# A change to a kernel

A Trainium2 kernel in raw Bass. Each change is traced through the code before it is run; then its result is given, and at the end why.

## The inputs

From the reference program:

~~~python
kernel_name = 'mk_cond_resid_d2_seqx_r4_ebd33e'
_drawn_inputs = setup_inputs
def setup_inputs(seed: int=0):
    np.random.seed(seed)
    _w = jnp.asarray
    def _rec_inputs():
        import jax
        import jax.numpy as jnp
        _rk = jax.random.key(seed)
        x = 7.22e-05 + 1 * jax.random.normal(jax.random.fold_in(_rk, 1), (8, 512, 256), jnp.float32)
        _lenS = 512 - jax.random.randint(jax.random.fold_in(_rk, 7), (8,), 0, max(1, 512 // 4) + 1, jnp.int32)
        _lenS2 = 512 - jax.random.randint(jax.random.fold_in(_rk, 8), (8,), 0, max(1, 512 // 4) + 1, jnp.int32)
        cond_8 = jax.random.uniform(jax.random.fold_in(_rk, 11), (8, 8), jnp.float32, 0.0, 0.999837)
        return (x, cond_8)
    x, cond_8 = _rec_inputs()
    def _L0_cond_setup():
        import jax, jax.numpy as jnp
        import numpy as np
        key = jax.random.key(seed)
        k1, k2, k3, k4, k5 = jax.random.split(key, 5)
        B, N, T, O, G = (32, 64, 256, 256, 8)
        x = jax.random.normal(k1, (B, N, T), dtype=jnp.float32)
        y = jax.random.uniform(k2, (B, G), dtype=jnp.float32)
        weight = jax.random.normal(k3, (G, O, T), dtype=jnp.float32) * (1.0 / np.sqrt(T))
        mask = jax.random.uniform(k4, (O, T), dtype=jnp.float32)
        bias = jax.random.normal(k5, (O,), dtype=jnp.float32)
        return {'x': x, 'y': y, 'weight': weight, 'mask': mask, 'bias': bias}
    _L0_cond_all = _L0_cond_setup()
    _L0_cond_in = {k: v for k, v in _L0_cond_all.items() if k in ('weight', 'mask', 'bias')}
    del _L0_cond_all
    def _L1_cond_setup():
        import jax, jax.numpy as jnp
        import numpy as np
        R = 16
        ALPHA = 32.0
        SCALING = ALPHA / R
        key = jax.random.key(seed)
        ks = jax.random.split(key, 6)
        B, T, C, O, E = (16, 375, 256, 256, 8)
        x = jax.random.normal(ks[0], (B, T, C), dtype=jnp.float32)
        w = jax.random.uniform(ks[1], (B, E), dtype=jnp.float32)
        W_base = jax.random.normal(ks[2], (O, C), dtype=jnp.float32) * 0.02
        b_base = jax.random.normal(ks[3], (O,), dtype=jnp.float32) * 0.02
        As = jax.random.normal(ks[4], (E, R, C), dtype=jnp.float32) * 0.02
        Bs = jax.random.normal(ks[5], (E, O, R), dtype=jnp.float32) * 0.02
        return {'x': x, 'w': w, 'W_base': W_base, 'b_base': b_base, 'As': As, 'Bs': Bs}
    _L1_cond_all = _L1_cond_setup()
    _L1_cond_in = {k: v for k, v in _L1_cond_all.items() if k in ('W_base', 'b_base', 'As', 'Bs')}
    del _L1_cond_all
    return {'x': x, 'cond_8': cond_8, 'L0_cond_weight': _L0_cond_in['weight'], 'L0_cond_mask': _L0_cond_in['mask'], 'L0_cond_bias': _L0_cond_in['bias'], 'L1_cond_W_base': _L1_cond_in['W_base'], 'L1_cond_b_base': _L1_cond_in['b_base'], 'L1_cond_As': _L1_cond_in['As'], 'L1_cond_Bs': _L1_cond_in['Bs']}
def setup_inputs(seed=0):
    import zlib
    import numpy as np
    out = dict(_drawn_inputs(seed))
    spreads = {}
    factors = {'L1_cond_b_base': 5.545}
    for name, (base, spread) in spreads.items():
        noise = np.random.default_rng([zlib.crc32(name.encode()), seed]).standard_normal(out[name].shape)
        drawn = base * np.exp(spread * noise) if base else spread * noise
        out[name] = jnp.asarray(drawn.astype(out[name].dtype))
    for name, factor in factors.items():
        out[name] = (out[name] * factor).astype(out[name].dtype)
    return out
~~~

## The kernel

This version passes the check below.

~~~python
import concourse.bass as bass
from concourse import mybir
from contextlib import ExitStack
def conditional_residual_kernel(nc: bass.Bass, head: bass.AP, rest: bass.AP, packs: bass.AP, factors_A: bass.AP,
                                factors_B: bass.AP,
                                base: bass.AP, rows: bass.AP, xT: bass.AP, outT: bass.AP):
    f32 = mybir.dt.float32
    f32r = mybir.dt.float32r
    bf16 = mybir.dt.bfloat16
    ALU = mybir.AluOpType
    ACT = mybir.ActivationFunctionType
    P = 128
    NB, _, XW = xT.shape
    NT = 2
    TOK = XW // NT
    C = base.shape[1] // NT
    H = P
    NG = 8
    TB = P // NG
    KQ = 2
    TQ = KQ * TB
    NQ = C // TQ
    MIXW = P
    EXPW = KQ * C
    PACKW = EXPW + NT * TQ
    SCALING = 32.0 / 16
    EARLY = 6
    LEAD = 4
    XBUF = 4
    W1BUF = 4
    WARM = 28
    assert packs.shape == (NQ - 1, P, PACKW)
    OB0, OB1, OA, OBT = NB, NB + NT, NB + 2 * NT, NB + 2 * NT + C
    cut = MIXW + C
    with ExitStack() as ctx:
        def sb(name, shape, dt=f32):
            return ctx.enter_context(nc.sbuf_tensor(name, shape, dt))
        def pb(name, shape):
            return ctx.enter_context(nc.psum_tensor(name, shape, f32))
        def sem(name):
            return ctx.enter_context(nc.semaphore(name))
        packs_sb = sb("packs_sb", [P, MIXW + NQ * PACKW])
        mix = packs_sb[:, 0:MIXW]
        def pack(q):
            at = MIXW + q * PACKW
            return (packs_sb[:, at:at + EXPW].rearrange("p (k c) -> p k c", k=KQ),
                    packs_sb[:, at + EXPW:at + PACKW].rearrange("p (j t) -> p j t", j=NT))
        lora_sb = sb("lora_sb", [P, OBT + C])
        cond_er = lora_sb[:, 0:NB]
        bias0 = lora_sb[:, OB0:OB0 + NT]
        bias1 = lora_sb[:, OB1:OB1 + NT]
        A_er = lora_sb[:, OA:OA + C]
        B_er = lora_sb[:, OBT:OBT + C]
        base_sb = sb("base_sb", [P, NT, C])
        rows_sb = sb("rows_sb", [P, NT + 1, C])
        base_rows = rows_sb[:, 0:NT, :]
        bias0_row = rows_sb[:, NT, :]
        x_sb = sb("x_sb", [P, NB, NT, TOK])
        warm = sb("warm", [P, 128], bf16)
        ident = sb("ident", [P, P])
        row_products = sb("row_products", [P, C])
        A_bias0 = sb("A_bias0", [P, 1])
        base_bias0 = sb("base_bias0", [P, NT])
        bias_sum = sb("bias_sum", [P, NT])
        fixed_bias = sb("fixed_bias", [P, NT])
        low_bias = sb("low_bias", [P, NB])
        bias_sb = sb("bias_sb", [P, NT, NB])
        B_hi = sb("B_hi", [P, C], f32r)
        B_lo = sb("B_lo", [P, C], f32r)
        A_hi = sb("A_hi", [P, NB, C], f32r)
        A_lo = sb("A_lo", [P, NB, C], f32r)
        W1 = sb("W1", [P, W1BUF, NT, C])
        W1_hi = sb("W1_hi", [P, W1BUF, NT, C], f32r)
        W1_lo = sb("W1_lo", [P, W1BUF, NT, C], f32r)
        W0 = sb("W0", [P, NB, NT, C])
        W0_hi = sb("W0_hi", [P, 2, NT, C], f32r)
        W0_lo = sb("W0_lo", [P, 2, NT, C], f32r)
        M_hi = sb("M_hi", [P, 2, NT, C], f32r)
        M_lo = sb("M_lo", [P, 2, NT, C], f32r)
        def diagonal(b):
            return W0[:, b].rearrange("p j (k c) -> p (j k) c", k=NT)[:, 0:2 * NT:NT + 1, :]
        x_hi = sb("x_hi", [P, XBUF, NT, TOK], f32r)
        x_lo = sb("x_lo", [P, XBUF, NT, TOK], f32r)
        out_sb = sb("out_sb", [P, 2, NT, TOK])
        ps_out = [pb(f"ps_out{i}", [P, TOK]) for i in range(2 * NT)]
        ps_merge = [pb(f"ps_merge{i}", [P, NT, C]) for i in range(2)]
        ps_lora = [pb(f"ps_lora{i}", [P, NT, C]) for i in range(2)]
        ps_mix = ps_out
        ps_last = ps_lora[0][:, 0, :]
        ps_bias = ps_lora[1][:, 0, 0:NT * NB].rearrange("p (j b) -> p j b", j=NT)
        mix_in, lora_arrived, base_in, rows_in = sem("mix_in"), sem("lora_arrived"), sem("base_in"), sem("rows_in")
        B_arrived = sem("B_arrived")
        pack_in = [sem(f"pack_in{q}") for q in range(NQ)]
        x_in = [sem(f"x_in{b}") for b in range(NB)]
        warm_set, ident_zero, ident_done = sem("warm_set"), sem("ident_zero"), sem("ident_done")
        base_done, dots_done, low_done, fixed_done = sem("base_done"), sem("dots_done"), sem("low_done"), sem("fixed_done")
        bias_mm, bias_done, bhi_done, blo_done = sem("bias_mm"), sem("bias_done"), sem("bhi_done"), sem("blo_done")
        ahi_done, alo_done = sem("ahi_done"), sem("alo_done")
        lora_mm, w1_done, w1hi_done, w1lo_done = sem("lora_mm"), sem("w1_done"), sem("w1hi_done"), sem("w1lo_done")
        mix_mm, w0_done, w0hi_done, w0lo_done = sem("mix_mm"), sem("w0_done"), sem("w0hi_done"), sem("w0lo_done")
        ramp_hi, ramp_first, ramp_lo = sem("ramp_hi"), sem("ramp_first"), sem("ramp_lo")
        eye_first, eye_second, eye_done = sem("eye_first"), sem("eye_second"), sem("eye_done")
        merge_mm, mhi_done, mlo_done = sem("merge_mm"), sem("mhi_done"), sem("mlo_done")
        xhi_done, xlo_done = sem("xhi_done"), sem("xlo_done")
        apply_mm = sem("apply_mm")
        out_done = [sem(f"out_done{j}") for j in range(NT)]
        last_done = sem("last_done")
        stored = [[sem(f"stored{i}{j}") for j in range(NT)] for i in range(2)]
        block = ctx.enter_context(nc.Block())
        @block.sync
        def _(sp):
            sp.dma_start(lora_sb[:, 0:OBT], factors_A).then_inc(lora_arrived, 16)
            sp.dma_start(packs_sb[:, 0:cut], head).then_inc(mix_in, 16)
            for q in (1, 2, 4, 6, 7):
                at = MIXW + q * PACKW
                sp.dma_start(packs_sb[:, at:at + PACKW], packs[q - 1]).then_inc(pack_in[q], 16)
            for b in range(NB):
                sp.dma_start(x_sb[:, b], xT[b].rearrange("p (j n) -> p j n", j=NT)).then_inc(x_in[b], 16)
                if b == 0:
                    sp.dma_start(rows_sb[:, :, :], rows.rearrange("p (j c) -> p j c", j=NT + 1)).then_inc(rows_in, 16)
            for b in range(NB):
                for j in range(NT):
                    if b < NB - 1 or j < NT - 1:
                        sp.wait_ge(out_done[j], b + 1)
                        sp.dma_start(outT[b, j], out_sb[:, b % 2, j, :]).then_inc(stored[b % 2][j], 16)
            sp.wait_ge(last_done, 1)
            sp.dma_start(outT[NB - 1, 1, :, 0:TOK // 2],
                         out_sb[:, 1, 1, 0:TOK // 2]).then_inc(stored[1][1], 16)
            sp.wait_ge(out_done[1], NB)
            sp.dma_start(outT[NB - 1, 1, :, TOK // 2:TOK],
                         out_sb[:, 1, 1, TOK // 2:TOK]).then_inc(stored[1][1], 16)
            for i in range(2):
                for j in range(NT):
                    sp.wait_ge(stored[i][j], 16 * (NB // 2 + (i == 1 and j == 1)))
        @block.gpsimd
        def _(pool):
            pool.memset(ident[:, :], 0.0).then_inc(ident_zero, 1)
            pool.wait_ge(ident_zero, 1)
            pool.affine_select(out=ident[:, :], in_=ident[:, :], compare_op=ALU.not_equal, fill=1.0,
                               base=0, pattern=[[-1, P]], channel_multiplier=1).then_inc(ident_done, 1)
            pool.wait_ge(ident_done, 1)
            pool.wait_ge(base_in, 16)
            for j in range(NT):
                diag = base_sb[:, j, j * P:(j + 1) * P]
                pool.tensor_tensor(diag, diag, ident[:, :], ALU.add).then_inc(base_done, 1)
            def w1_lo(b):
                pool.wait_ge(w1hi_done, b + 1)
                if b >= W1BUF:
                    pool.wait_ge(merge_mm, b - W1BUF + 1)
                pool.tensor_tensor(W1_lo[:, b % W1BUF], W1[:, b % W1BUF], W1_hi[:, b % W1BUF].bitcast(f32),
                                   ALU.subtract).then_inc(w1lo_done, 1)
            def w0_lo(b):
                pool.wait_ge(w0hi_done, b - 1)
                pool.wait_ge(merge_mm, b - 1)
                pool.tensor_tensor(W0_lo[:, b % 2], W0[:, b], W0_hi[:, b % 2].bitcast(f32),
                                   ALU.subtract).then_inc(w0lo_done, 1)
            def eye(b):
                pool.tensor_tensor(diagonal(b), diagonal(b), ident[:, :].unsqueeze(1).to_broadcast([P, NT, P]),
                                   ALU.add).then_inc(eye_done, 1)
            w1_lo(0)
            pool.wait_ge(w0_done, NQ // 2)
            pool.tensor_tensor(W0[:, 0:2, 0, 0:H], W0[:, 0:2, 0, 0:H], ident[:, :].unsqueeze(1).to_broadcast([P, 2, P]),
                               ALU.add).then_inc(eye_first, 1)
            w1_lo(1)
            pool.wait_ge(ramp_hi, 1)
            pool.tensor_tensor(W0_lo[:, :, :, 0:H], W0[:, 0:2, :, 0:H], W0_hi[:, :, :, 0:H].bitcast(f32),
                               ALU.subtract).then_inc(ramp_first, 1)
            w1_lo(2)
            pool.wait_ge(w0_done, NQ)
            pool.wait_ge(xlo_done, 1)
            eye(2)
            for b in range(NB):
                if b + 2 < NB:
                    w0_lo(b + 2)
                if b + 3 < NB:
                    eye(b + 3)
                    w1_lo(b + 3)
        @block.scalar
        def _(act):
            def a_hi(b):
                nc.scalar.activation(A_hi[:, b], A_er, ACT.Copy,
                                     scale=cond_er[:, b:b + 1]).then_inc(ahi_done, 1)
            def w1_hi(b):
                act.wait_ge(w1_done, b + 1)
                if b >= W1BUF:
                    act.wait_ge(merge_mm, b - W1BUF + 1)
                nc.scalar.activation(W1_hi[:, b % W1BUF], W1[:, b % W1BUF], ACT.Copy).then_inc(w1hi_done, 1)
            def w0_hi(b):
                act.wait_ge(eye_done, b - 1)
                act.wait_ge(merge_mm, b - 1)
                nc.scalar.activation(W0_hi[:, b % 2], W0[:, b], ACT.Copy).then_inc(w0hi_done, 1)
            def m_hi(b):
                act.wait_ge(merge_mm, b + 1)
                if b >= 2:
                    act.wait_ge(apply_mm, 2 * (b - 1))
                nc.scalar.activation(M_hi[:, b % 2], ps_merge[b % 2][:, :, :], ACT.Copy).then_inc(mhi_done, 1)
            def split_x_hi(b):
                act.wait_ge(x_in[b], 16)
                if b >= XBUF:
                    act.wait_ge(apply_mm, 2 * (b - XBUF + 1))
                nc.scalar.activation(x_hi[:, b % XBUF], x_sb[:, b], ACT.Copy).then_inc(xhi_done, 1)
            def out0(b):
                act.wait_ge(apply_mm, 2 * b + 1)
                if b == 0:
                    act.wait_ge(bias_done, 1)
                if b >= 2:
                    act.wait_ge(stored[b % 2][0], 16 * (b // 2))
                nc.scalar.activation(out_sb[:, b % 2, 0, :], ps_out[b % 2 * NT][:, :], ACT.Identity,
                                     bias=bias_sb[:, 0, b:b + 1]).then_inc(out_done[0], 1)
            act.dma_start(lora_sb[:, OBT:OBT + C], factors_B).then_inc(B_arrived, 16)
            act.dma_start(packs_sb[:, cut:MIXW + PACKW], rest).then_inc(pack_in[0], 16)
            act.dma_start(base_sb[:, :, :], base.rearrange("p (j o) -> p j o", j=NT)).then_inc(base_in, 16)
            for q in (3, 5):
                at = MIXW + q * PACKW
                act.dma_start(packs_sb[:, at:at + PACKW], packs[q - 1]).then_inc(pack_in[q], 16)
            act.wait_ge(lora_arrived, 16)
            a_hi(0)
            for b in range(1, EARLY):
                a_hi(b)
            w1_hi(0)
            w1_hi(1)
            act.wait_ge(eye_first, 1)
            nc.scalar.activation(W0_hi[:, 0:2, :, 0:H], W0[:, 0:2, :, 0:H], ACT.Copy).then_inc(ramp_hi, 1)
            w1_hi(2)
            split_x_hi(0)
            for b in range(2):
                act.wait_ge(eye_second, 1)
                nc.scalar.activation(W0_hi[:, b, :, H:C], W0[:, b, :, H:C], ACT.Copy).then_inc(ramp_hi, 1)
            w1_hi(3)
            m_hi(0)
            split_x_hi(1)
            w0_hi(2)
            for b in range(NB):
                if b + 1 < NB:
                    m_hi(b + 1)
                if EARLY <= b + 5 < NB:
                    a_hi(b + 5)
                if b + 2 < NB:
                    split_x_hi(b + 2)
                out0(b)
                if 4 <= b + 3 < NB:
                    w1_hi(b + 3)
                if b + 3 < NB:
                    w0_hi(b + 3)
            b = NB - 1
            act.wait_ge(apply_mm, 2 * b + 2)
            act.wait_ge(stored[b % 2][1], 16 * (b // 2))
            nc.scalar.activation(out_sb[:, b % 2, 1, 0:TOK // 2], ps_out[b % 2 * NT + 1][:, 0:TOK // 2], ACT.Identity,
                                 bias=bias_sb[:, 1, b:b + 1]).then_inc(last_done, 1)
        @block.vector
        def _(dve):
            nc.vector.memset(warm[:, :], 0.0).then_inc(warm_set, 1)
            def a_lo(b):
                dve.wait_ge(ahi_done, b + 1)
                nc.vector.scalar_tensor_tensor(out=A_lo[:, b], in0=A_er, scalar=cond_er[:, b:b + 1],
                                               in1=A_hi[:, b].bitcast(f32),
                                               op0=ALU.mult, op1=ALU.subtract).then_inc(alo_done, 1)
            def w1(b):
                dve.wait_ge(lora_mm, b + 1)
                if b >= W1BUF:
                    dve.wait_ge(w1lo_done, b - W1BUF + 1)
                nc.vector.tensor_tensor(W1[:, b % W1BUF], ps_lora[b % 2][:, :, :], base_sb[:, :, :],
                                        ALU.add).then_inc(w1_done, 1)
            def w0(q):
                dve.wait_ge(mix_mm, q + 1)
                dve.wait_ge(pack_in[q], 16)
                ts = slice(q * TQ, (q + 1) * TQ)
                nc.vector.tensor_tensor(
                    W0[:, :, :, ts].rearrange("p b j t -> p j b t"),
                    ps_mix[q % 4][:, :].rearrange("p (j b t) -> p j b t", j=NT, t=TQ),
                    pack(q)[1].unsqueeze(2).to_broadcast([P, NT, NB, TQ]),
                    ALU.mult).then_inc(w0_done, 1)
            def split_x_lo(b):
                dve.wait_ge(xhi_done, b + 1)
                if b >= XBUF:
                    dve.wait_ge(apply_mm, 2 * (b - XBUF + 1))
                nc.vector.tensor_tensor(x_lo[:, b % XBUF], x_sb[:, b], x_hi[:, b % XBUF].bitcast(f32),
                                        ALU.subtract).then_inc(xlo_done, 1)
            def m_lo(b):
                dve.wait_ge(mhi_done, b + 1)
                if b >= 2:
                    dve.wait_ge(apply_mm, 2 * (b - 1))
                nc.vector.tensor_tensor(M_lo[:, b % 2], ps_merge[b % 2][:, :, :], M_hi[:, b % 2].bitcast(f32),
                                        ALU.subtract).then_inc(mlo_done, 1)
            def out1(b):
                dve.wait_ge(apply_mm, 2 * b + 2)
                if b >= 2:
                    dve.wait_ge(stored[b % 2][1], 16 * (b // 2))
                nc.vector.tensor_scalar(out_sb[:, b % 2, 1, :], ps_out[b % 2 * NT + 1][:, :],
                                        bias_sb[:, 1, b:b + 1], None, ALU.add).then_inc(out_done[1], 1)
            def dot(row, out):
                return nc.vector.tensor_tensor_reduce(out=row_products[:, :], in0=row, in1=bias0_row, scale=1.0,
                                                      scalar=0.0, op0=ALU.mult, op1=ALU.add, accum_out=out)
            def ramp_low(b):
                dve.wait_ge(ramp_hi, b + 2)
                nc.vector.tensor_tensor(W0_lo[:, b, :, H:C], W0[:, b, :, H:C], W0_hi[:, b, :, H:C].bitcast(f32),
                                        ALU.subtract).then_inc(ramp_lo, 1)
            dve.wait_ge(B_arrived, 16)
            nc.vector.tensor_scalar(B_hi[:, :], B_er, SCALING, None, ALU.mult).then_inc(bhi_done, 1)
            dve.wait_ge(bhi_done, 1)
            nc.vector.scalar_tensor_tensor(out=B_lo[:, :], in0=B_er, scalar=SCALING, in1=B_hi[:, :].bitcast(f32),
                                           op0=ALU.mult, op1=ALU.subtract).then_inc(blo_done, 1)
            dve.wait_ge(lora_arrived, 16)
            for b in range(LEAD + 1):
                a_lo(b)
            w0(0)
            w0(1)
            dve.wait_ge(base_done, NT)
            w1(0)
            w0(2)
            w1(1)
            w0(3)
            w0(4)
            w1(2)
            w0(5)
            w0(6)
            w1(3)
            w0(7)
            dve.wait_ge(w0_done, NQ)
            nc.vector.tensor_tensor(W0[:, 0:2, 1, H:C], W0[:, 0:2, 1, H:C], ident[:, :].unsqueeze(1).to_broadcast([P, 2, P]),
                                    ALU.add).then_inc(eye_second, 1)
            ramp_low(0)
            ramp_low(1)
            split_x_lo(0)
            m_lo(0)
            dve.wait_ge(rows_in, 16)
            dot(A_er, A_bias0[:, :]).then_inc(dots_done, 1)
            dve.wait_ge(dots_done, 1)
            nc.vector.tensor_scalar(low_bias[:, :], cond_er, A_bias0[:, :], SCALING,
                                    ALU.mult, ALU.mult).then_inc(low_done, 1)
            m_lo(1)
            split_x_lo(1)
            for j in range(NT):
                dve.wait_ge(dots_done, 1 + j)
                dot(base_rows[:, j, :], base_bias0[:, j:j + 1]).then_inc(dots_done, 1)
            nc.vector.tensor_tensor(bias_sum[:, :], bias0, bias1, ALU.add).then_inc(fixed_done, 1)
            dve.wait_ge(fixed_done, 1)
            dve.wait_ge(dots_done, 1 + NT)
            nc.vector.tensor_tensor(fixed_bias[:, :], bias_sum[:, :], base_bias0[:, :], ALU.add).then_inc(fixed_done, 1)
            dve.wait_ge(fixed_done, 2)
            dve.wait_ge(bias_mm, 1)
            for j in range(NT):
                last = nc.vector.tensor_scalar(bias_sb[:, j, :], ps_bias[:, j, :], fixed_bias[:, j:j + 1], None, ALU.add)
            last.then_inc(bias_done, 1)
            dve.wait_ge(bias_done, 1)
            for b in range(1, NB):
                out1(b - 1)
                if b + 4 < NB:
                    a_lo(b + 4)
                if b + 3 < NB:
                    w1(b + 3)
                if b + 1 < NB:
                    split_x_lo(b + 1)
                    m_lo(b + 1)
            b = NB - 1
            dve.wait_ge(apply_mm, 2 * b + 3)
            dve.wait_ge(stored[b % 2][1], 16 * (b // 2))
            nc.vector.tensor_scalar(out_sb[:, b % 2, 1, TOK // 2:TOK], ps_last,
                                    bias_sb[:, 1, b:b + 1], None, ALU.add).then_inc(out_done[1], 1)
        @block.tensor
        def _(pe):
            def product(out, terms, lo_ready=None, mid_ready=None):
                for n, (hi_l, _, hi_r, _) in enumerate(terms):
                    nc.tensor.matmul(out, hi_l, hi_r, start=(n == 0), stop=False)
                if mid_ready is not None:
                    pe.wait_ge(*mid_ready)
                for hi_l, _, _, lo_r in terms:
                    nc.tensor.matmul(out, hi_l, lo_r, start=False, stop=False)
                if lo_ready is not None:
                    pe.wait_ge(*lo_ready)
                for n, (_, lo_l, hi_r, _) in enumerate(terms):
                    mm = nc.tensor.matmul(out, lo_l, hi_r, start=False, stop=(n == len(terms) - 1))
                return mm
            def lora(b):
                pe.wait_ge(ahi_done, b + 1)
                if b == 0:
                    pe.wait_ge(bhi_done, 1)
                if b >= 2:
                    pe.wait_ge(w1_done, b - 1)
                if b == 5:
                    pe.wait_ge(bias_done, 1)
                for j in range(NT):
                    cols = slice(j * P, (j + 1) * P)
                    mm = product(ps_lora[b % 2][:, j, :],
                                 [(A_hi[:, b, cols], A_lo[:, b, cols], B_hi[:, :], B_lo[:, :])],
                                 lo_ready=(alo_done, b + 1),
                                 mid_ready=(blo_done, 1) if b == 0 and j == 0 else None)
                mm.then_inc(lora_mm, 1)
            def mixed(q):
                if q == 0:
                    pe.wait_ge(mix_in, 16)
                else:
                    pe.wait_ge(pack_in[q], 16)
                if q >= 4:
                    pe.wait_ge(w0_done, q - 3)
                dst = ps_mix[q % 4][:, :].rearrange("p (j b k t) -> p j b k t", j=NT, k=KQ, t=TB)
                for k in range(KQ):
                    if q == 0 and k == 1:
                        pe.wait_ge(pack_in[0], 16)
                    for j in range(NT):
                        mm = nc.tensor.matmul(dst[:, j, :, k, :], pack(q)[0][:, k, j * P:(j + 1) * P], mix,
                                              start=True, stop=True)
                mm.then_inc(mix_mm, 1)
            def merge_half(b, i, lo_ready):
                rows = slice(i * P, (i + 1) * P)
                return product(ps_merge[b % 2][:, i, :],
                               [(W0_hi[:, b % 2, j, rows], W0_lo[:, b % 2, j, rows],
                                 W1_hi[:, b % W1BUF, j], W1_lo[:, b % W1BUF, j]) for j in range(NT)], lo_ready)
            def merge(b):
                pe.wait_ge(w0hi_done, b - 1)
                pe.wait_ge(w1lo_done, b + 1)
                pe.wait_ge(mlo_done, b - 1)
                for i in range(NT):
                    mm = merge_half(b, i, (w0lo_done, b - 1))
                mm.then_inc(merge_mm, 1)
            def apply(b):
                pe.wait_ge(mhi_done, b + 1)
                pe.wait_ge(xlo_done, b + 1)
                m_lo_ready = (mlo_done, b + 1)
                for i in range(NT):
                    if b >= 2:
                        pe.wait_ge(out_done[i], b - 1)
                    cols = slice(i * P, (i + 1) * P)
                    whole = b < NB - 1 or i < NT - 1
                    for n in [slice(0, TOK)] if whole else [slice(0, TOK // 2), slice(TOK // 2, TOK)]:
                        bank = ps_out[b % 2 * NT + i][:, n] if n.start == 0 else ps_last
                        product(bank, [(M_hi[:, b % 2, j, cols], M_lo[:, b % 2, j, cols],
                                        x_hi[:, b % XBUF, j, n], x_lo[:, b % XBUF, j, n]) for j in range(NT)],
                                m_lo_ready).then_inc(apply_mm, 1)
            pe.wait_ge(warm_set, 1)
            for _ in range(WARM):
                nc.tensor.matmul(ps_merge[0][:, 0, 0:P], warm[:, :], warm[:, :], start=True, stop=True)
            lora(0)
            lora(1)
            for q in range(4):
                mixed(q)
            lora(2)
            mixed(4)
            mixed(5)
            lora(3)
            mixed(6)
            mixed(7)
            for b in range(2):
                pe.wait_ge(ramp_hi, 1)
                pe.wait_ge(w1lo_done, b + 1)
                merge_half(b, 0, (ramp_first, 1))
            lora(4)
            for b in range(2):
                pe.wait_ge(ramp_hi, 2 + b)
                merge_half(b, 1, (ramp_lo, 1 + b)).then_inc(merge_mm, 1)
            pe.wait_ge(w0_done, NQ)
            apply(0)
            pe.wait_ge(w1_done, 4)
            pe.wait_ge(low_done, 1)
            for i in range(NT):
                mm = nc.tensor.matmul(ps_bias[:, i, :], B_er[:, i * P:(i + 1) * P], low_bias[:, :],
                                      start=True, stop=True)
            mm.then_inc(bias_mm, 1)
            for b in range(1, NB):
                if b + 1 < NB:
                    merge(b + 1)
                apply(b)
                if b + LEAD < NB:
                    lora(b + LEAD)
def kernel(x, cond_8, L0_cond_weight, L0_cond_mask, L0_cond_bias,
           L1_cond_W_base, L1_cond_b_base, L1_cond_As, L1_cond_Bs):
    import numpy as np
    import concourse.bacc as bacc
    from concourse.bass_utils import run_bass_kernel_spmd
    P = 128
    x, cond, weight, mask, bias0, base, bias1, As, Bs = (
        np.asarray(a) for a in (x, cond_8, L0_cond_weight, L0_cond_mask, L0_cond_bias,
                                L1_cond_W_base, L1_cond_b_base, L1_cond_As, L1_cond_Bs))
    NB, TOK, C = x.shape
    G = weight.shape[0]
    NT = C // P
    TB = P // G
    R = As.shape[1]
    def halves(a):
        return np.ascontiguousarray(a.reshape(NT, P, -1).transpose(1, 0, 2).reshape(P, -1))
    KQ = 2
    TQ = KQ * TB
    NQ = C // TQ
    mix = np.zeros((G, TB, NB, TB), cond.dtype)
    for t in range(TB):
        mix[:, t, :, t] = cond.T
    experts = weight.reshape(G, C, NQ, KQ, TB).transpose(0, 4, 2, 3, 1).reshape(P, NQ, KQ * C)
    masks = mask.reshape(NT, P, NQ, TQ).transpose(1, 2, 0, 3).reshape(P, NQ, NT * TQ)
    packs = np.concatenate([mix.reshape(P, P), np.concatenate([experts, masks], axis=2).reshape(P, -1)], axis=1)
    A_er = As.reshape(G * R, C)
    lora = np.concatenate([np.repeat(cond.T, R, axis=0), halves(bias0[:, None]), halves(bias1[:, None]),
                           A_er, Bs.transpose(0, 2, 1).reshape(G * R, C)], axis=1)
    rows = np.concatenate([halves(base), np.broadcast_to(bias0, (P, C))], axis=1)
    xT = np.ascontiguousarray(x.transpose(0, 2, 1).reshape(NB, NT, P, TOK).transpose(0, 2, 1, 3).reshape(NB, P, NT * TOK))
    cut = P + C
    first = P + packs.shape[1] // NQ - P // NQ
    arrays = {"head": packs[:, :cut], "rest": packs[:, cut:first],
              "packs": packs[:, first:].reshape(P, NQ - 1, -1).transpose(1, 0, 2),
              "factors_A": lora[:, :-C], "factors_B": lora[:, -C:], "base": halves(base.T), "rows": rows, "xT": xT}
    arrays = {n: np.ascontiguousarray(a) for n, a in arrays.items()}
    nc = bacc.Bacc("TRN2", target_bir_lowering=False, num_devices=1)
    f32 = mybir.dt.float32
    args = [nc.dram_tensor(f"{n}_dram", a.shape, f32, kind="ExternalInput").ap() for n, a in arrays.items()]
    outT = nc.dram_tensor("outT_dram", (NB, NT, P, TOK), f32, kind="ExternalOutput").ap()
    conditional_residual_kernel(nc, *args, outT)
    r = run_bass_kernel_spmd(nc, [{f"{n}_dram": a for n, a in arrays.items()}], core_ids=[0])
    got = np.asarray(r.results[0]["outT_dram"])
    return np.ascontiguousarray(got.reshape(NB, C, TOK).transpose(0, 2, 1))
~~~

## The check

Each version is built for the chip and then run in the instruction-level simulator with its race detector on. The run must end, and the outputs must be finite and agree with the reference within bounds. A version can fail by a data race, a semaphore race, a deadlock, NaN or inf, wrong values, a read of memory that it has not written, or a refusal by the build. The simulator fills memory that was never written with NaN and refuses most reads of bytes that still belong to an earlier tile.

## Change 1, to the kernel above

~~~diff
--- before.py
+++ after.py
@@ -127,11 +127,11 @@
             sp.dma_start(outT[NB - 1, 1, :, 0:TOK // 2],
                          out_sb[:, 1, 1, 0:TOK // 2]).then_inc(stored[1][1], 16)
             sp.wait_ge(out_done[1], NB)
-            sp.dma_start(outT[NB - 1, 1, :, TOK // 2:TOK],
-                         out_sb[:, 1, 1, TOK // 2:TOK]).then_inc(stored[1][1], 16)
+            sp.dma_start(outT[NB - 1, 1, :, 3 * TOK // 4:TOK],
+                         out_sb[:, 1, 1, 3 * TOK // 4:TOK]).then_inc(stored[1][1], 16)
             for i in range(2):
                 for j in range(NT):
-                    sp.wait_ge(stored[i][j], 16 * (NB // 2 + (i == 1 and j == 1)))
+                    sp.wait_ge(stored[i][j], 16 * (NB // 2 + 2 * (i == 1 and j == 1)))
         @block.gpsimd
         def _(pool):
             pool.memset(ident[:, :], 0.0).then_inc(ident_zero, 1)
@@ -247,6 +247,12 @@
             act.wait_ge(stored[b % 2][1], 16 * (b // 2))
             nc.scalar.activation(out_sb[:, b % 2, 1, 0:TOK // 2], ps_out[b % 2 * NT + 1][:, 0:TOK // 2], ACT.Identity,
                                  bias=bias_sb[:, 1, b:b + 1]).then_inc(last_done, 1)
+            act.wait_ge(apply_mm, 2 * b + 3)
+            nc.scalar.activation(out_sb[:, b % 2, 1, TOK // 2:3 * TOK // 4], ps_last[:, 0:TOK // 4], ACT.Identity,
+                                 bias=bias_sb[:, 1, b:b + 1]).then_inc(last_done, 1)
+            act.wait_ge(last_done, 2)
+            act.dma_start(outT[b, 1, :, TOK // 2:3 * TOK // 4],
+                          out_sb[:, 1, 1, TOK // 2:3 * TOK // 4]).then_inc(stored[1][1], 16)
         @block.vector
         def _(dve):
             nc.vector.memset(warm[:, :], 0.0).then_inc(warm_set, 1)
@@ -355,7 +361,7 @@
             b = NB - 1
             dve.wait_ge(apply_mm, 2 * b + 3)
             dve.wait_ge(stored[b % 2][1], 16 * (b // 2))
-            nc.vector.tensor_scalar(out_sb[:, b % 2, 1, TOK // 2:TOK], ps_last,
+            nc.vector.tensor_scalar(out_sb[:, b % 2, 1, 3 * TOK // 4:TOK], ps_last[:, TOK // 4:TOK // 2],
                                     bias_sb[:, 1, b:b + 1], None, ALU.add).then_inc(out_done[1], 1)
         @block.tensor
         def _(pe):
~~~

### Trace

1. Inventory, in diff order.
 - SP hunk: the last store of `outT[7, 1]` shrinks from columns 256:512 to 384:512, and the final wait on `stored[1][1]` changes.
 - ACT hunk: a wait on `apply_mm`, an activation from `ps_last[:, 0:TOK // 4]` to `out_sb[:, 1, 1, 256:384]` with an increment of `last_done`, a wait on `last_done`, and a DMA that increments `stored[1][1]`.
 - DVE hunk: the last `tensor_scalar` now reads `ps_last[:, 128:256]` and writes `out_sb[:, 1, 1, 384:512]`.

2. Sizes: NB = 8, TOK = 512, C = 256, NT = 2. `ps_last = ps_lora[0][:, 0, :]` is [128, 256] fp32, so `0:TOK // 4` is columns 0:128 and `TOK // 4:TOK // 2` is 128:256. Together they cover all of `ps_last`. PE puts tokens 256:512 there, because `bank` is `ps_last` when `n.start` is 256. Local 0:128 is tokens 256:384 and local 128:256 is tokens 384:512. The destinations match, and the three stores cover 0:256, 256:384 and 384:512 exactly once.

3. Does the final SP wait count correctly? `outT[b, 1]` for b = 1, 3, 5 gives 48 on `stored[1][1]`. At b = 7 there are two stores from SP and one from ACT, another 48. The total is 96. The wait is 16 * (4 + 2 * 1) = 96, and the other three semaphores still wait for 64, from four stores each. Only the complete total is awaited, so the order in which the ACT and SP stores land cannot satisfy it early.

4. Can a b = 7 increment meet the earlier wait for 48 on the same semaphore? ACT waits `stored[b % 2][1]` >= 16 * 3 before its first-half activation. SP issues the first-half store only after `last_done` >= 1, which that activation raises. The new ACT DMA comes after the same wait. The last SP store needs `out_done[1]` = 8, which follows DVE's own wait for 48. So no b = 7 increment exists before 48 has been reached by the three older stores alone. DVE's wait for 48 may run after some of those increments, but 48 was already complete then.

5. `last_done`: ACT increments it twice, once for each activation. SP waits for 1, which only the first can supply, since ACT executes in FIFO order. ACT waits for 2 before its DMA. This wait matters because the issuing sequencer must not launch the DMA before the activation's write completes; the increment is attached to the activation itself, so completion is covered. SP's first-half store reads only 0:256, which the first activation wrote.

6. `apply_mm`: `apply(0)` through `apply(6)` give 14, and `apply(7)` gives 15 for i = 0, 16 for the first half of i = 1, and 17 for the second half. ACT's added wait is 2 * 7 + 3 = 17, reachable and only after the last product. PE does not wait on the new activation, so no cycle appears. `out_done[1]` still reaches 8: seven from `out1(0)` to `out1(6)`, one from the tail.

7. Are ACT's operands ready and legal? `bias_sb[:, 1, 7:8]` is a [P, 1] pointer scalar. ACT waited for `bias_done` at `out0(0)`. The PSUM read is fp32 and the output goes to SBUF. The old contents of `out_sb[:, 1, 1, 256:384]` were stored at b = 5, whose completion is covered by ACT's wait for 48. DVE's narrowed write touches 384:512 only, so the SBUF destinations are disjoint. Data in `ps_last` is finished at 17.

8. Does splitting `ps_last` over two engines keep the bank rule? `ps_lora[0]` is [128, 2, 256] fp32, 2048 bytes per partition, one bank. Both halves of the split lie in it, over all four quadrants. The lines are, on ACT:
 `act.wait_ge(apply_mm, 2 * b + 3)` then a read of `ps_last[:, 0:TOK // 4]`;
 on DVE:
 `dve.wait_ge(apply_mm, 2 * b + 3)` then `dve.wait_ge(stored[b % 2][1], 16 * (b // 2))` then a read of `ps_last[:, TOK // 4:TOK // 2]`.
 Is either read ordered behind the other? ACT's increment is `last_done`, which only SP and ACT wait on. DVE's increment is `out_done[1]`, which ACT never waits on, and PE has no later wait. Nothing orders them.

9. Could time keep them apart anyway? ACT's previous activation starts at `apply_mm` = 16 and handles 256 columns, about 172 + 256 cycles at 1.2 GHz, roughly 360 ns. PE meanwhile runs six matmuls of 256 columns for the last product; even at one column per 2.4 GHz cycle that is about 640 ns. ACT is therefore probably parked on 17 when the last product ends. DVE has finished `out1(6)` and its 48 is long satisfied, so it is parked on the same 17. One increment releases both, and each streams 128 elements per partition out of the same bank.

10. The columns are disjoint and both accesses are reads, so is that harmless? The Trainium skill's PSUM page says no: two different engines on one bank and 32-partition quadrant collide, ScalarE read with VectorE read included, even at disjoint columns, and the readers mostly get wrong data. Its rule is to guard by bank and quadrant, not by address.

11. Contrast with the rest of the code. `m_lo` reads `ps_merge[b % 2]` only after `mhi_done`, so ACT and DVE take turns on that bank. `out0` reads `ps_out[0]` or `ps_out[2]`, while `out1` reads `ps_out[1]` or `ps_out[3]`. In the earlier tail, ACT reads `ps_out[3]` while DVE reads `ps_lora[0]`. The new pair is the first unordered ACT and DVE sharing of one bank.

12. PE's earlier use of that bank: `w1(6)` read `ps_lora[0]`. Its result feeds `w1_hi(6)` and `w1_lo(6)`, and `merge(7)` waits for `w1lo_done` >= 8 before `apply(7)`. That order stands.

13. Weighing: values, counts, DMA ordering and completion all close. The open fault is the unordered pair of reads of bank `ps_lora[0]`, released by the same semaphore value. The forecast is a PSUM bank conflict reported as a race. The remaining doubt is whether the detector treats two reads of disjoint columns as a conflict; if it does not, the numbers would be right.

Verdict before the run: it fails with a data race (chance of passing: 25 in 100).

### Result

The version failed with a data race.

~~~text
PsumBankConflict: PSUM bank conflict (core 0): DVE READ(ps_lora0) and the earlier Activation READ(ps_lora0) both use PSUM bank 6, partitions 0-31, and nothing orders them: the earlier instruction is Activation instruction #56 and engine DVE is only synchronized with Activation instructions through #52.
Prior Instruction I-296 : ACT Activation wait:S[apply_mm]>=17 out=[dt.float32@out_sb_set+1792:[[2048, 128], [1, 128]]] in=[dt.float32@ps_lora0_set:[[512, 128], [1, 128]], dt.float32@bias_sb_set+15:[[16, 128], [1, 1]], 1, 0] func=ActivationFunctionType.Identity  update:S[last_done]++1
Current Instruction I-454 : DVE TensorScalarPtr wait:S[stored11]>=48 out=[dt.float32@out_sb_set+1920:[[2048, 128], [1, 128]]] in=[dt.float32@ps_lora0_set+128:[[512, 128], [1, 128]], dt.float32@bias_sb_set+15:[[16, 128], [1, 1]]] op0=AluOpType.add reverse0=False op1=AluOpType.bypass reverse1=False apply_transpose=False is_tensor_scalar_addr=False is_scalar_tensor_tensor=False is_tensor_tensor_scan=False negate_second_output=False  update:S[out_done1]++1
~~~

## Trying a fix

Step 8 found this fault. Activation I-296 reads `ps_lora0` columns 0:128, DVE I-454 reads 128:256 of the same bank 6. DVE is synchronized through Activation #52, the read is #56. DVE must wait for that read's own increment, `last_done` = 2.

~~~diff
--- before.py
+++ after.py
@@ -362,4 +362,5 @@
             dve.wait_ge(apply_mm, 2 * b + 3)
             dve.wait_ge(stored[b % 2][1], 16 * (b // 2))
+            dve.wait_ge(last_done, 2)
             nc.vector.tensor_scalar(out_sb[:, b % 2, 1, 3 * TOK // 4:TOK], ps_last[:, TOK // 4:TOK // 2],
                                     bias_sb[:, 1, b:b + 1], None, ALU.add).then_inc(out_done[1], 1)
~~~

The second `last_done` increment comes from the completed ACT read, so the DVE read of that bank must follow it. ACT's tail waits only for `apply_mm`, `stored[1][1]` and its own `last_done`, none of which needs the final DVE instruction, so no cycle forms. Both engines keep their quarters and stores. Store totals remain 96 and 64. The small remaining risk is a fault hidden behind the first, perhaps in the store counts shared by SP and ACT. Chance of passing: 93 in 100.

The patched version passed the check.

The run confirms that ordering the DVE read behind the ACT read removes the conflict and that the counts close; the patched version was not run on a chip. The patch cures the fault, giving up the overlap of the two last reads. "DVE must wait" is too strong: ACT could instead await `out_done[1]` = 8, or PE could put one quarter in a free bank such as `ps_lora[1]`, which would keep the overlap.

## Why change 1 failed

The Trainium skill's PSUM page gives the rule: ScalarE and VectorE reads of one bank and quadrant at once collide, even at disjoint columns. Before the change no order was needed, because ACT's tail read only `ps_out[3]` beside DVE's `ps_lora[0]`. On a chip, overlapping reads would raise `PSUM_COLLISION` and mostly return wrong data. One increment releases both, so overlap is likely; not run.

The trace in hindsight. The forecast was right. Steps 8 and 10 decided it, and both hold. Recounted: 48 + 48 = 96 on `stored[1][1]`, 64 on the other three, `apply_mm` 14, 15, 16, 17, and six matmuls of 256 columns, 640 ns at 2.4 GHz. The result settles step 13's doubt: the detector does object to two reads of disjoint columns. The patched version keeps these counts and passes, which agrees with steps 3 to 6. Step 9's timing remains an estimate, not run, but the verdict does not rest on it.

To carry over. When two different engines access PSUM, reads and writes alike, check the bank and quadrant rather than the columns. If they share both, look for a chain of semaphores, direct or through another engine, from the completion of one access to the start of the other; a shared wait on the producer orders neither behind the other.
